# A change to a kernel

A Trainium2 kernel in raw Bass. Each change is traced through the code before it is run; then its result is given, and at the end why.

## The inputs

The reference program's inputs, by name, type and shape:

~~~text
x: float32 [1250, 512]
src: int32 [20000]
dst: int32 [20000]
edge_weight: float32 [20000]
node_vec1: float32 [1250, 1]
L0_gnn_W: float32 [512, 512]
L1_gnn_f_w1: float32 [64, 16]
L1_gnn_f_b1: float32 [16]
L1_gnn_f_w2: float32 [16, 16]
L1_gnn_f_b2: float32 [16]
L1_gnn_s1_w: float32 [4, 16, 512]
L1_gnn_s1_b: float32 [4, 512]
L1_gnn_b1_w: float32 [4, 16, 512]
L1_gnn_b1_b: float32 [4, 512]
L1_gnn_wq: float32 [4, 512, 512]
L1_gnn_bq: float32 [4, 512]
L1_gnn_wk: float32 [4, 512, 512]
L1_gnn_bk: float32 [4, 512]
L1_gnn_wv: float32 [4, 512, 512]
L1_gnn_bv: float32 [4, 512]
L1_gnn_wo: float32 [4, 512, 512]
L1_gnn_bo: float32 [4, 512]
L1_gnn_s2_w: float32 [4, 16, 512]
L1_gnn_s2_b: float32 [4, 512]
L1_gnn_b2_w: float32 [4, 16, 512]
L1_gnn_b2_b: float32 [4, 512]
L1_gnn_m_w1: float32 [4, 512, 512]
L1_gnn_m_b1: float32 [4, 512]
L1_gnn_m_w2: float32 [4, 512, 512]
L1_gnn_m_b2: float32 [4, 512]
L2_gnn_eps: float32 [1]
L2_gnn_W1: float32 [512, 512]
L2_gnn_b1: float32 [512]
L2_gnn_gamma1: float32 [512]
L2_gnn_beta1: float32 [512]
L2_gnn_W2: float32 [512, 512]
L2_gnn_b2: float32 [512]
L2_gnn_gamma2: float32 [512]
L2_gnn_beta2: float32 [512]
L3_gnn_Ws: float32 [8, 512, 64]
L3_gnn_Wb: float32 [8, 64]
L3_gnn_a_w: float32 [8, 128]
L3_gnn_a_b: float32 [8]
~~~

## The kernel

This version passes the check below. Parts that the changes do not touch are left out, as marked.

~~~python
from contextlib import ExitStack
import numpy as np
import concourse.bass as bass
from concourse import mybir
ALU = mybir.AluOpType
ACT = mybir.ActivationFunctionType
AX = mybir.AxisListType
F32 = mybir.dt.float32
F32R = mybir.dt.float32r
BF16 = mybir.dt.bfloat16
F16 = mybir.dt.float16
I32 = mybir.dt.int32
NODES, DIM, EDGES = 1250, 512, 20000
TILE = 125
TILES = NODES // TILE
# ... lines 16 to 18 left out
BANDS = -(-NODES // BAND)
# ... lines 20 to 27 left out
LAYERS1, HEADS1, HDIM1 = 4, 4, 128
COND, FREQS = 16, 32
HEADS3, HDIM3 = 8, 64
# ... lines 31 to 33 left out
    at = [start]
# ... lines 35 to 40 left out
def edge_bands(nc, fx, psum, src, dst, weight, count_rows, x):
    with ExitStack() as ctx:
        def sem(name):
            return ctx.enter_context(nc.semaphore(name))
# ... lines 45 to 66 left out
        row = place("band_span_rows", [1, 6, BANDS], F32)
# ... lines 68 to 76 left out
        own = sem("vector_setup_step")
# ... lines 78 to 95 left out
        def _(sp):
# ... lines 97 to 103 left out
            sp.dma_start(fx.nodes[0:TILE], x.rearrange("(t p) d -> p t d", p=TILE)).then_inc(x_loaded, 16)
# ... lines 105 to 120 left out
        def _(dve):
            steps = [0]
            def step(ins):
                steps[0] += 1
                ins.then_inc(own, 1)
                dve.wait_ge(own, steps[0])
# ... lines 127 to 137 left out
            for c, n in ((0, 128), (1, 32)):
                for e in range(2):
                    v.tensor_scalar(ext_b[0:n, e, c, :], ones[0:n, 0:BANDS], ext[0:n, e, c:c + 1], None,
                                    ALU.mult).then_inc(spread, 1)
# ... lines 142 to 145 left out
            step(v.tensor_scalar(up[:, 1, :], up_i[:, :], -1.0, float(ETILES), ALU.mult, ALU.add))
# ... lines 147 to 160 left out
            step(v.scalar_tensor_tensor(h[:, 1, :], low, band_at[0:BANDS, 1:2], h[:, 0, :], ALU.is_le, ALU.mult))
            step(v.tensor_tensor(h[:, 0, :], h[:, 1, :], up[0:BANDS, 1, :], ALU.mult))
            step(v.tensor_tensor(h[:, 2, :], h[:, 1, :], up[0:BANDS, 0, :], ALU.mult))
            step(v.tensor_reduce(span[0:BANDS, 2:3], h[:, 0, :], AX.X, ALU.max))
            step(v.tensor_reduce(span[0:BANDS, 3:4], h[:, 2, :], AX.X, ALU.max))
            step(v.tensor_scalar(span[0:BANDS, 2:3], span[0:BANDS, 2:3], -1.0, float(ETILES), ALU.mult, ALU.add))
            step(v.tensor_tensor(span[0:BANDS, 3:4], span[0:BANDS, 3:4], span[0:BANDS, 2:3], ALU.subtract))
            step(v.tensor_scalar(span[0:BANDS, 3:4], span[0:BANDS, 3:4], 1.0 / SETS, (SETS // 2) / SETS, ALU.mult, ALU.add))
            step(v.tensor_scalar(span[0:BANDS, 3:4], span[0:BANDS, 3:4], 12582912.0, None, ALU.add))
            step(v.tensor_scalar(span[0:BANDS, 1:2], span[0:BANDS, 3:4], -12582912.0, 1.0, ALU.add, ALU.max))
            step(v.tensor_scalar(span[0:BANDS, 3:4], span[0:BANDS, 1:2], -float(SETS), float(ETILES), ALU.mult, ALU.add))
            v.tensor_tensor(span[0:BANDS, 0:1], span[0:BANDS, 2:3], span[0:BANDS, 3:4], ALU.min).then_inc(spanned, 1)
            dve.wait_ge(spanned, 3)
            for k in range(2):
                step(v.tensor_copy(row[0:1, k, :], psum[0:1, 5 * BANK + 64 * k:5 * BANK + 64 * k + BANDS]))
            step(v.memset(row[0:1, 3, :], 1.0))
            step(v.tensor_tensor_scan(row[0:1, 4, :], row[0:1, 3, :], row[0:1, 1, :], 0.0, ALU.mult, ALU.add))
            step(v.tensor_tensor(row[0:1, 5, :], row[0:1, 4, :], row[0:1, 1, :], ALU.subtract))
            step(v.scalar_tensor_tensor(row[0:1, 2, :], row[0:1, 5, :], float(SETS), row[0:1, 0, :], ALU.mult, ALU.subtract))
            step(v.tensor_scalar(row[0:1, 2, :], row[0:1, 2, :], float(ETILES), None, ALU.add))
            step(v.tensor_copy(row_i[0:1, 0, :], row[0:1, 5, :]))
            step(v.tensor_copy(row_i[0:1, 1, :], row[0:1, 4, :]))
            step(v.tensor_copy(row_i[0:1, 2, :], row[0:1, 2, :]))
            v.memset(row[0:1, 3, :], 1.0).then_inc(ready, 1)
# ... lines 185 to 190 left out
            for b in range(BANDS):
                end, skew = load(dve, 1, b), load(dve, 2, b)
                with dve.Fori(begin, end) as n:
# ... lines 194 to 197 left out
                    for k in range(SETS):
# ... lines 199 to 205 left out
                        if k == 0:
                            dve.wait_ge(band_half, n + 1)
                            v.tensor_tensor(
# ... lines 209 to 211 left out
                                ALU.mult).then_inc(oh_ready, 1)
# ... lines 213 to 307 left out
SPLIT_ROWS, LOW_ROWS = 48, 32
UNIT3 = HDIM1 ** 0.5
BEND3 = 0.8 * UNIT3
class LastWeights:
    def __init__(self, nc):
        place = packer(nc, WORK_AT + TILES * DIM * 4)
        self.bias_a = place("score_bias_row", [128, HEADS3], F32)
# ... lines 315 to 322 left out
class Fixed:
    def __init__(self, nc):
# ... lines 325 to 333 left out
        self.moments = place("norm_moments", [128, 2, 2], F32)
        self.std = place("norm_std", [128, 2], F32)
        self.rstd = place("norm_rstd", [128, 2], F32)
        self.shift = place("norm_shift", [128, 2], F32)
        self.qkb = place("head_biases", [128, 3, LAYERS1 * HEADS1], F32)
        self.peak = place("row_peaks", [128, 2, 2], F32)
        self.mass = place("row_masses", [128, TILES, 3], F32)
        self.nodes = packer(nc, WORK_AT)("nodes", [128, TILES, DIM], F32)
        self.count_src = packer(nc, LOGS_AT)("counts", [128, TILES, WIDE], F32)
        self.count_dst = packer(nc, LOGS_AT)("counts_by_target", [128, TILES, WIDE], F32)
        self.before = packer(nc, HEADW_AT)("layer_input", [128, TILES, DIM], F32)
# ... lines 345 to 348 left out
        self.diagonal = place("diagonal", [128, TILE], F32)
ROW_PARTS = ((0, 112), (112, TILE))
def wait_apart(eng, fx, sem, value):
    eng.wait_ge(sem, value)
    eng.sem_inc(fx.passed, 1)
def norm_stats(dve, fx, at, rows, own, own_value, var_ready):
    dve.bn_stats(fx.stats[0:TILE, at, :], rows).then_inc(own, 1)
    wait_apart(dve, fx, own, own_value)
    dve.bn_aggr(fx.moments[0:TILE, at, :], fx.stats[0:TILE, at, :]).then_inc(var_ready, 1)
# ... lines 358 to 363 stand in the diff
    return dve.tensor_scalar(out, rows, fx.moments[0:TILE, at, 0:1], fx.rstd[0:TILE, at:at + 1],
                             ALU.subtract, ALU.mult)
def log_counts(dve, counts, logs, scale, ready, own, steps):
    steps[0] += 1
    dve.tensor_scalar(counts, counts, 0.0, MASKED, ALU.is_equal, ALU.mult).then_inc(own, 1)
    dve.wait_ge(own, steps[0])
    dve.scalar_tensor_tensor(counts, logs, scale, counts, ALU.mult, ALU.add).then_inc(ready, 1)
def first_layer(nc, fx, psum, log_rows, w0, noise, f_w1, f_b1, f_w2, f_b2, bq, bk, b1):
    with ExitStack() as ctx:
        def sem(name):
            return ctx.enter_context(nc.semaphore(name))
# ... lines 375 to 394 left out
        own = sem("noise_step")
# ... lines 396 to 407 left out
        var_ready = sem("variance_ready")
        std_ready = sem("std_ready")
        rstd_own = sem("rstd_step")
# ... lines 411 to 436 left out
        def _(dve):
            steps = [0]
            def step(ins):
                steps[0] += 1
                ins.then_inc(own, 1)
                dve.wait_ge(own, steps[0])
# ... lines 443 to 445 left out
            dve.tensor_scalar(lane[0:FREQS, 0:1], lane[0:FREQS, 3:4], 1.0, rate, ALU.add, ALU.mult)
            dve.tensor_scalar(lane[FREQS:, 0:1], lane[FREQS:, 3:4], 1.0 - FREQS, rate, ALU.add, ALU.mult)
# ... lines 448 to 452 left out
            step(dve.tensor_scalar(phase[:, :], phase[:, :], lane[:, 0:1], None, ALU.mult))
            step(dve.tensor_scalar(turns[:, :], phase[:, :], 0.5 / PI, lane[:, 1:2], ALU.mult, ALU.add))
            step(dve.tensor_scalar(turns[:, :], turns[:, :], 12582912.0, None, ALU.add))
            step(dve.tensor_scalar(turns[:, :], turns[:, :], -12582912.0, None, ALU.add))
            step(dve.scalar_tensor_tensor(phase[:, :], turns[:, :], -6.28125, phase[:, :], ALU.mult, ALU.add))
            step(dve.scalar_tensor_tensor(phase[:, :], turns[:, :], -(2 * PI - 6.28125), phase[:, :], ALU.mult, ALU.add))
# ... lines 459 to 463 left out
            for t in range(TILES):
                counts = fx.count_src[0:TILE, t, 0:NODES]
                dve.wait_ge(log_plain, t + 1)
                log_counts(dve, counts, logs[0:TILE, t % 2, :], HDIM1 ** 0.5, log_ready, own, steps)
            for i in range(TILES + 1):
                if i < TILES:
                    row = fx.nodes[0:TILE, i, :]
                    dve.wait_ge(prod, i + 1)
                    dve.scalar_tensor_tensor(row, psum[0:TILE, (6 + i % 2) * BANK:(7 + i % 2) * BANK], 0.0, row,
                                             ALU.max, ALU.add).then_inc(added, 1)
                    dve.wait_ge(added, i + 1)
                    norm_stats(dve, fx, i % 2, row, stat_own, i + 1, var_ready)
                if i >= 1:
                    row = fx.nodes[0:TILE, i - 1, :]
                    dve.wait_ge(std_ready, i)
                    norm_rows(dve, fx, (i - 1) % 2, row, row, rstd_own, i)
        @block.scalar
        def _(act):
# ... lines 482 to 484 left out
            nc.scalar.activation(inner[:, :], psum[0:COND, 3 * BANK:3 * BANK + NODES], ACT.Silu,
                                 bias=fb1[:, :]).then_inc(inner_ready, 1)
            act.wait_ge(cond_prod, 1)
            nc.scalar.activation(plain[:, :], psum[0:96, 3 * BANK:3 * BANK + NODES], ACT.Identity, bias=fb2[:, :]).then_inc(cond_ready, 1)
            for t in range(TILES):
                if t >= 2:
                    act.wait_ge(log_ready, t - 1)
                nc.scalar.activation(logs[0:TILE, t % 2, :], fx.count_src[0:TILE, t, 0:NODES], ACT.Ln,
                                     bias=fx.tiny[0:TILE, :]).then_inc(log_plain, 1)
# ... lines 494 to 497 left out
            for t in range(TILES):
                act.wait_ge(var_ready, t + 1)
                norm_std(nc, fx, t % 2, std_ready)
        @block.tensor
        def _(pe):
            def edge_sum(c):
                for k in range(TILES):
                    for a, z in CUTS:
                        mm = pe.matmul(psum[:, (c % 2) * 3 * BANK + a:(c % 2) * 3 * BANK + z],
                                       fx.nodes[0:TILE, k, c * 128:(c + 1) * 128], fx.weight_src[0:TILE, k, a:z],
# ... lines 508 to 538 left out
def second_layer(nc, fx, psum, spill, count_rows, next_eps, wq, wk, wv, wo, m1, m2, bv, bo, b2, s1, sb1, t1, tb1, s2, sb2, t2, tb2):
    with ExitStack() as ctx:
        def sem(name):
            return ctx.enter_context(nc.semaphore(name))
# ... lines 543 to 579 left out
        def sem(name):
            return ctx.enter_context(nc.semaphore("L1_" + name))
# ... lines 582 to 594 left out
        var_ready = sem("var_ready")
        std_ready = sem("std_ready")
        finish_own = sem("finish_own")
        rstd_own = sem("rstd_own")
        shift_ready = sem("norm_shift_ready")
        xn_ready = sem("normed_rows_ready")
        y_ready = sem("y_ready")
# ... lines 602 to 636 left out
        counts_loaded = sem("counts_loaded")
        eps_loaded = sem("next_eps_loaded")
        diagonal_own = sem("diagonal_step")
# ... lines 640 to 646 left out
        AFTER = TILES + 2
        HIDDEN_AT = {5: (0,), 6: (1,), 7: (2,), 8: (3,), 9: (4,), 10: (5,), 11: (6, 7), 12: (8,), 13: (9,)}
        PROJECT_AT = {AFTER + TILES: (0,), AFTER + TILES + 1: (1,), AFTER + TILES + 2: (2,), AFTER + TILES + 3: (3, 4, 5)}
        SPILLS = ((0, 4), (4, 8), (8, TILES))
        COUNT_PIECES = ((0, 2), (2, 6), (6, TILES))
        def bank(n):
            return psum[:, n * BANK:(n + 1) * BANK]
        def cols(t):
            return slice(t * TILE, (t + 1) * TILE)
        def norm_at(bp, s):
            if bp >= 0 and 0 <= s < TILES:
                return bp, 1, s
            if bp < LAYERS1 - 1 and 0 <= s - AFTER < TILES:
                return bp + 1, 0, s - AFTER
            return None
        def steps_of(bp, more):
            return range(0 if bp >= 0 else AFTER, AFTER + TILES + (more if bp < LAYERS1 - 1 else 0))
        def kept_rows(t):
            return early[0:TILE, t, :] if t < EARLY else fx.nodes[0:TILE, t, :]
# ... lines 666 to 686 left out
        def by_tile(rows):
            return rows.rearrange("p (d n) -> p d n", n=TILE)
        def row_scores(dve, scores, i, T, scale):
            p = fx.peak[0:TILE, T % 2]
            dve.tensor_tensor_reduce(prob[0:TILE, T % 2, :], scores, fx.count_src[0:TILE, i, 0:NODES], scale, MASKED,
                                     ALU.add, ALU.max, p[:, 0:1]).then_inc(scored, 1)
            dve.wait_ge(scored, T + 1)
            dve.tensor_scalar(p[:, 1:2], p[:, 0:1], MASKED * 1e-5, -1.0, ALU.max, ALU.mult).then_inc(peaked, 1)
        def row_mass(dve, i, T):
# ... lines 696 to 699 left out
            dve.reciprocal(m[:, 2:3], m[:, 1:2]).then_inc(inverted, 1)
        block = ctx.enter_context(nc.Block())
        @block.sync
        def _(sp):
# ... lines 704 to 711 left out
            def condition(b, mats, ph):
                if b > 0 or ph == 1:
                    sp.wait_ge(conds_ready, 2 * b + ph)
                for k, (w, bias) in enumerate(mats):
                    sp.dma_start(raw[0:COND, k, :], w[b:b + 1].rearrange("a c n -> (a c) n")).then_inc(raw_loaded, 16)
                    sp.dma_start(raw[COND:COND + 1, k, :], bias[b:b + 1, :]).then_inc(raw_loaded, 16)
# ... lines 718 to 721 left out
            def target_counts(k):
                t0, t1_ = COUNT_PIECES[k]
                if k == 0:
                    sp.wait_ge(scored, 40 * LAYERS1)
                    sp.wait_ge(fx.logs_kept, 32)
                by_tile = count_rows[0:NODES, :].rearrange("(t p) s -> p t s", p=TILE)
                for a, z in ROW_PARTS:
                    sp.dma_start(fx.count_dst[a:z, t0:t1_, 0:NODES], by_tile[a:z, t0:t1_]).then_inc(counts_loaded, 16)
            def block_inputs(b):
# ... lines 731 to 740 left out
                for t0, t1_ in SPILLS:
                    sp.wait_ge(x_done, 10 * b + t1_)
                    for a, z in ROW_PARTS:
                        sp.dma_start(spill[b].rearrange("(t p) d -> p t d", p=TILE)[a:z, t0:t1_], fx.nodes[a:z, t0:t1_]).then_inc(x_spilled, 16)
# ... lines 745 to 748 left out
            for b in range(LAYERS1):
# ... lines 750 to 776 left out
                for k, t in enumerate(range(EARLY, TILES, 2)):
                    for a, z in ROW_PARTS:
                        sp.dma_start(fx.nodes[a:z, t:t + 2], kept[a:z, t:t + 2]).then_inc(x_back[k], 16)
# ... lines 780 to 783 left out
                if b == LAYERS1 - 1:
# ... lines 785 to 790 left out
                if b == LAYERS1 - 1:
# ... lines 792 to 795 left out
                if b < LAYERS1 - 1:
                    block_inputs(b + 1)
            sp.wait_ge(mod_ready, 20 * LAYERS1)
            sp.wait_ge(conds_ready, 2 * LAYERS1)
# ... lines 800 to 803 left out
            for k in range(len(SPILLS)):
                sp.wait_ge(x_back[k], 32 * LAYERS1 + 32)
            sp.wait_ge(counts_loaded, 32 * len(COUNT_PIECES))
        @block.gpsimd
        def _(pool):
# ... lines 809 to 830 left out
            def between(bp):
                b = bp
                if b >= 0:
# ... lines 834 to 845 left out
                    def with_second_bias(t):
                        if t == 0:
                            pool.wait_ge(bias_loaded, 48 * b + 48)
                        pool.wait_ge(y_ready, 20 * b + 10 + t + 1)
                        nc.gpsimd.tensor_tensor(fx.nodes[0:TILE, t, :], fx.nodes[0:TILE, t, :], row_a[0:TILE, :],
# ... lines 851 to 854 left out
                    for i in range(4):
                        split(b, 16 + i, wa[0][:, i, :], wa[1][:, i, :])
                    for t in range(6, TILES):
                        with_output_bias(t)
                    for t in range(7):
                        with_second_bias(t)
                    pool.wait_ge(o_prod, 10 * b + 10)
                    for i in range(4):
# ... lines 863 to 868 stand in the diff
                        pool.wait_ge(x2_biased, 10 * b)
                    condition(b, 0)
                    if b > 0:
                        pool.wait_ge(h_prod, 10 * b)
                    for i in range(4):
                        split(b, i, wa[0][:, i, :], wa[1][:, i, :])
                    if b > 0:
# ... lines 876 to 889 left out
            for b in range(LAYERS1):
# ... lines 891 to 906 left out
            between(LAYERS1 - 1)
        @block.tensor
        def _(pe):
            def modulation(b, ph, t):
                L = 20 * b + 10 * ph + t
                pe.wait_ge(conds_ready, 2 * b + ph + 1)
                if L >= 1:
                    pe.wait_ge(y_ready, L)
# ... lines 915 to 917 left out
            def turn_rows(b, ph, t):
                L = 20 * b + 10 * ph + t
                pe.wait_ge(y_ready, L + 1)
                if L >= 2:
                    pe.wait_ge(y_low, L - 1)
# ... lines 923 to 985 left out
            def between(bp):
                for s in steps_of(bp, 4):
                    if bp >= 0 and s < TILES:
                        output_rows(bp, s)
                    if bp >= 0 and s >= AFTER and s - AFTER < TILES:
                        second_rows(bp, s - AFTER)
# ... lines 992 to 998 left out
                    if bp < LAYERS1 - 1:
                        if 0 <= s - AFTER - 4 < TILES:
                            value_rows(bp + 1, s - AFTER - 4)
                        for c in PROJECT_AT.get(s, ()):
                            project(bp + 1, 0, c)
            for b in range(LAYERS1):
# ... lines 1005 to 1047 left out
            between(LAYERS1 - 1)
        @block.scalar
        def _(act):
            def turned_high(b, ph, t):
                act.wait_ge(y_turned, 20 * b + 10 * ph + t + 1)
                nc.scalar.activation(y_h[:, :, cols(t)], bank(4 * (t % 2) + 2)[:, 0:4 * TILE].rearrange("p (c n) -> p c n", c=4),
                                     ACT.Copy).then_inc(y_high, 1)
            def std(b, ph, t):
                act.wait_ge(var_ready, 20 * b + 10 * ph + t + 1)
                norm_std(nc, fx, t % 2, std_ready)
            def normed(b, ph, t):
                act.wait_ge(shift_ready, 20 * b + 10 * ph + t + 1)
# ... lines 1060 to 1065 stand in the diff
                    act.wait_ge(conds_ready, 2 * b)
                    act.wait_ge(mod_ready, 20 * b)
                nc.scalar.activation(sw[64:96], raw[:, :, :], ACT.Copy).then_inc(cond_own, 1)
                nc.scalar.activation(sw[0:32], raw[:, :, :], ACT.Copy).then_inc(cond_own, 1)
            def projected_high(b, h, c):
                w, cut = projection_of(h, c)
                wait_apart(act, fx, proj_prod, 24 * b + 6 * h + c + 1)
                nc.scalar.activation(projected(h, c, 0), bank(projection_bank(h, c))[:, 0:CUTS[cut][1] - CUTS[cut][0]], ACT.Identity,
                                     bias=fx.qkb[:, w, HEADS1 * b + h:HEADS1 * b + h + 1]).then_inc(proj_high, 1)
            def hidden_rows(b, k):
# ... lines 1076 to 1078 left out
                for j in (2 * half, 2 * half + 1):
                    wait_apart(act, fx, h_prod, 10 * b + k + 1)
                    nc.scalar.activation(hidden[:, n % 2, j, :], bank(4 + half)[:, 256 * (j % 2):256 * (j % 2) + 250], ACT.Relu,
                                         bias=fx.qkb[:, 2, CHUNKS * b + j:CHUNKS * b + j + 1]).then_inc(h_rows, 1)
                if half == 1:
                    act.wait_ge(h_rows, 20 * b + 4 * n + 4)
                    nc.scalar.activation(y_h[:, :, 250 * n:250 * n + 250], hidden[:, n % 2], ACT.Copy).then_inc(h_high, 1)
            def between(bp):
                b = bp + 1
                if bp < 0:
                    condition_high(b)
# ... lines 1090 to 1095 stand in the diff
                        normed(*norm_at(bp, s - 1))
                    if norm_at(bp, s - 2):
                        turned_high(*norm_at(bp, s - 2))
                    if bp >= 0:
                        for k in HIDDEN_AT.get(s, ()):
                            hidden_rows(bp, k)
                    if b < LAYERS1:
                        if bp >= 0 and s == AFTER - 1:
                            condition_high(b)
                        t = s - AFTER - 5
                        if 0 <= t < TILES:
                            act.wait_ge(v_sum, 10 * b + t + 1)
                            if t == 0 and b > 0:
                                act.wait_ge(h_low, 5 * b)
                            nc.scalar.activation(v_h[0:TILE, t, :], vf[0:TILE, t % 2, :], ACT.Copy).then_inc(v_high, 1)
                        t = s - AFTER - 4
                        if 0 <= t < TILES:
                            act.wait_ge(v_prod, 10 * b + t + 1)
                            if t >= 2:
                                act.wait_ge(v_low, 10 * b + t - 1)
# ... lines 1116 to 1121 stand in the diff
                act.wait_ge(x_spilled, 96 * b + 96)
                def attended_high(c):
                    act.wait_ge(proj_prod, 24 * b + 24)
                    act.wait_ge(o_done, 40 * b + 10 * c + 10)
                    nc.scalar.activation(y_h[:, c, :], attended[:, c, :], ACT.Copy).then_inc(att_high, 1)
                def output_weights_high(i):
                    act.wait_ge(qk_done, 40 * b + 40)
                    act.wait_ge(stage_loaded[i % 2], 16 * (12 * b + i // 2 + 1))
                    nc.scalar.activation(wb[0][:, i - 12, :], stage[:, i % 2, :], ACT.Copy).then_inc(split_high, 1)
                def exponentials(h, i):
                    T = 40 * b + 10 * h + i
                    act.wait_ge(peaked, T + 1)
                    nc.scalar.activation(prob[0:TILE, T % 2, :], prob[0:TILE, T % 2, :], ACT.Exp,
                                         bias=fx.peak[0:TILE, T % 2, 1:2],
                                         accum_out=fx.mass[0:TILE, i, 0:1]).then_inc(exped, 1)
                def high_part(h, i):
# ... lines 1138 to 1141 left out
                    nc.scalar.activation(parts[0:TILE, T % 2, 0:TILES, 0:TILE], by_tile(prob[0:TILE, T % 2, :]), ACT.Copy,
                                         scale=fx.mass[0:TILE, i, 2:3]).then_inc(part_high, 1)
# ... lines 1144 to 1176 left out
            between(LAYERS1 - 1)
        @block.vector
        def _(dve):
            def stats(b, ph, t):
                L = 20 * b + 10 * ph + t
                norm_stats(dve, fx, t % 2, fx.nodes[0:TILE, t, :], stats_own, L + 1, var_ready)
            def scale(b, ph, t):
                L = 20 * b + 10 * ph + t
                k = slice(t % 2, t % 2 + 1)
                dve.wait_ge(std_ready, L + 1)
                dve.reciprocal(fx.rstd[0:TILE, k], fx.std[0:TILE, k]).then_inc(rstd_own, 1)
                dve.wait_ge(rstd_own, L + 1)
                dve.scalar_tensor_tensor(fx.shift[0:TILE, k], fx.moments[0:TILE, t % 2, 0:1], -1.0, fx.rstd[0:TILE, k],
                                         ALU.mult, ALU.mult).then_inc(shift_ready, 1)
            def finish(b, ph, t):
                L = 20 * b + 10 * ph + t
                dve.wait_ge(xn_ready, L + 1)
                if L >= 2:
                    dve.wait_ge(y_turned, L - 1)
                dve.wait_ge(mod_ready, L + 1)
                dve.scalar_tensor_tensor(yr[0:TILE, t % 2, :], bank(0)[0:TILE], 1.0, xn[0:TILE, t % 2, :],
                                         ALU.add, ALU.mult).then_inc(finish_own, 1)
                dve.wait_ge(finish_own, L + 1)
                dve.tensor_tensor(yr[0:TILE, t % 2, :], yr[0:TILE, t % 2, :], bank(1)[0:TILE],
                                  ALU.add).then_inc(y_ready, 1)
# ... lines 1202 to 1209 left out
                dve.scalar_tensor_tensor(projected(h, c, 1), bank(projection_bank(h, c))[:, 0:CUTS[cut][1] - CUTS[cut][0]],
                                         fx.qkb[:, w, HEADS1 * b + h:HEADS1 * b + h + 1], projected(h, c, 0).bitcast(F32),
                                         ALU.add, ALU.subtract).then_inc(proj_low, 1)
            def joined(t):
                row = fx.nodes[0:TILE, t, :]
                if t == 0:
                    dve.wait_ge(eps_loaded, 16)
# ... lines 1217 to 1237 stand in the diff
                dve.tensor_tensor(y_l[:, :, at], hidden[:, n % 2], y_h[:, :, at].bitcast(F32),
                                  ALU.subtract).then_inc(h_low, 1)
            def between(bp):
                for s in steps_of(bp, 5):
                    if norm_at(bp, s - 2):
                        finish(*norm_at(bp, s - 2))
                    if bp >= 0 and s < TILES:
                        dve.wait_ge(o_prod, 10 * bp + s + 1)
                        dve.wait_ge(x_biased, 10 * bp + s + 1)
                        if s < EARLY:
                            dve.wait_ge(o_done, 40 * bp + 40)
                        dve.tensor_tensor(fx.nodes[0:TILE, s, :], bank(4 * (s % 2) + 3)[0:TILE], kept_rows(s),
# ... lines 1250 to 1256 stand in the diff
                        dve.wait_ge(x2_biased, 10 * bp + t + 1)
                        dve.tensor_tensor(fx.nodes[0:TILE, t, :], bank(4 * (t % 2) + 3)[0:TILE], fx.nodes[0:TILE, t, :],
                                          ALU.add).then_inc(x_done, 1)
                        dve.wait_ge(x_done, 10 * bp + 10 + t + 1)
                        if bp == LAYERS1 - 1:
                            joined(t)
                    if norm_at(bp, s):
                        stats(*norm_at(bp, s))
                    if norm_at(bp, s - 1):
                        scale(*norm_at(bp, s - 1))
                    if norm_at(bp, s - 3):
                        turned_low(*norm_at(bp, s - 3))
                    if bp >= 0:
                        for k in HIDDEN_AT.get(s - 1, ()):
                            if k % 2 == 1:
                                hidden_low(bp, k // 2)
                    if bp < LAYERS1 - 1:
# ... lines 1274 to 1280 stand in the diff
                dve.wait_ge(x_spilled, 96 * b + 96)
                dve.wait_ge(v_low, 10 * b + 10)
                def attended_low(c):
                    dve.wait_ge(att_high, 13 * b + c + 1)
                    dve.tensor_tensor(y_l[:, c, :], attended[:, c, :], y_h[:, c, :].bitcast(F32),
                                      ALU.subtract).then_inc(att_low, 1)
                def last_attended_low(i):
# ... lines 1288 to 1293 left out
                def low_part(h, i):
# ... lines 1295 to 1298 left out
                    dve.scalar_tensor_tensor(parts[0:TILE, T % 2, TILES:2 * TILES, 0:TILE], by_tile(prob[0:TILE, T % 2, :]),
                                             fx.mass[0:TILE, i, 2:3], parts[0:TILE, T % 2, 0:TILES, 0:TILE],
                                             ALU.mult, ALU.subtract).then_inc(part_low, 1)
# ... lines 1302 to 1330 left out
            between(LAYERS1 - 1)
def third_layer(nc, fx, lw, psum, count_rows, log_rows, w1, b1, g1, be1, w2, b2, g2, be2, ws, wb, a_w, a_b):
    with ExitStack() as ctx:
        def sem(name):
            return ctx.enter_context(nc.semaphore("L2_" + name))
        counts = fx.count_dst
        place = packer(nc, TURNED_AT)
        plane = [place(f"batch_plane_{k}", [128, CHUNKS, NODES], F32) for k in range(2)]
        place = packer(nc, VALUES_AT)
        w = [place(f"batch_weight_{k}", [128, CHUNKS, DIM], F32) for k in range(2)]
        lanes = place("batch_vectors", [128, 6, CHUNKS], F32)
        stats = place("batch_stats", [128, 2, 3, 6], F32)
        moments = place("batch_moments", [128, 2, 2], F32)
        affine = place("batch_affine", [128, 2, 4], F32)
        weighted = place("score_vector_products", [128, DIM], F32)
        last_loaded, logs_loaded, blocks_loaded = sem("last_weights_loaded"), sem("logs_loaded"), sem("diagonal_blocks_loaded")
# ... lines 1347 to 1352 stand in the diff
        def region(c):
            return psum[:, (c % 2) * 3 * BANK:(c % 2) * 3 * BANK + NODES]
        def bank(n):
            return psum[:, n * BANK:(n + 1) * BANK]
        block = ctx.enter_context(nc.Block())
        @block.sync
        def _(sp):
            for k, v in enumerate((w1, w2)):
# ... lines 1361 to 1364 left out
            for c in range(CHUNKS):
                sp.dma_start(lw.w_sb[:, c, :].rearrange("p (h d) -> p h d", h=HEADS3),
                             ws[:, c * 128:(c + 1) * 128, :].rearrange("h p d -> p h d")).then_inc(last_loaded, 16)
            sp.dma_start(lw.row_b[:, :], wb.rearrange("(a h) d -> a (h d)", a=1).broadcast_to([128, DIM])).then_inc(last_loaded, 16)
            sp.dma_start(lw.bias_a[:, :], a_b.rearrange("(a h) -> a h", a=1).broadcast_to([128, HEADS3])).then_inc(last_loaded, 16)
            for k in range(2):
                sp.dma_start(lw.score_rows[:, k, :].rearrange("p (h d) -> p h d", h=HEADS3),
                             a_w[:, k * HDIM3:(k + 1) * HDIM3].unsqueeze(0).broadcast_to([128, HEADS3, HDIM3])).then_inc(last_loaded, 16)
# ... lines 1373 to 1377 left out
            for t in range(TILES):
                at = slice(t * TILE, (t + 1) * TILE)
# ... lines 1380 to 1385 left out
        def _(dve):
# ... lines 1387 to 1391 left out
            by_head = weighted[:, :].rearrange("p (h d) -> p h d", h=HEADS3)
            dve.wait_ge(last_loaded, 16 * (CHUNKS + 4))
            for k in range(2):
                own_heads = slice(k * HEADS3, (k + 1) * HEADS3)
                for c in range(CHUNKS):
                    score_step(dve.tensor_tensor(weighted[:, :], lw.w_sb[:, c, :], lw.score_rows[:, k, :], ALU.mult))
                    score_step(dve.tensor_reduce(lw.score_w[:, c, own_heads], by_head, AX.X, ALU.add))
                score_step(dve.tensor_tensor(weighted[:, :], lw.row_b[:, :], lw.score_rows[:, k, :], ALU.mult))
                score_step(dve.tensor_reduce(lw.score_b[:, own_heads], by_head, AX.X, ALU.add))
            score_step(dve.tensor_tensor(lw.score_b[:, 0:HEADS3], lw.score_b[:, 0:HEADS3], lw.bias_a[:, :], ALU.add))
            ways = 2 * HEADS3
            score_step(dve.tensor_scalar(lw.score_w[:, :, 0:HEADS3], lw.score_w[:, :, 0:HEADS3], BEND3, None, ALU.mult))
            score_step(dve.tensor_scalar(lw.score_b[:, 0:HEADS3], lw.score_b[:, 0:HEADS3], BEND3, None, ALU.mult))
# ... lines 1405 to 1408 left out
            def absent(t):
                dve.tensor_scalar(lw.mask[0:TILE, t, :], counts[0:TILE, t, 0:NODES], 0.0, MASKED, ALU.is_equal, ALU.mult)
            dve.wait_ge(w_loaded, 128)
            for n in range(2 * CHUNKS):
# ... lines 1413 to 1419 left out
                dve.bn_aggr(moments[:, at, :], stats[:, at].rearrange("p q s -> p (q s)")).then_inc(b_var, 1)
                dve.wait_ge(b_std, n + 1)
                f = affine[:, at]
                dve.reciprocal(f[:, 1:2], f[:, 0:1]).then_inc(b_own, 1)
                dve.wait_ge(b_own, 6 * n + 4)
                dve.tensor_tensor(f[:, 2:3], f[:, 1:2], lanes[:, 3 * k + 1, j:j + 1], ALU.mult).then_inc(b_own, 1)
                dve.wait_ge(b_own, 6 * n + 5)
                dve.tensor_tensor(f[:, 3:4], f[:, 2:3], moments[:, at, 0:1], ALU.mult).then_inc(b_own, 1)
# ... lines 1428 to 1432 left out
                    for t in range(2):
                        absent(2 * (n - n // CHUNKS) + t)
            for i in range(TILES + 1):
                if i < TILES:
                    row = fx.nodes[0:TILE, i, :]
                    dve.wait_ge(turned, i + 1)
                    dve.tensor_tensor(row, bank(6 + i % 2)[0:TILE], row, ALU.add).then_inc(added, 1)
# ... lines 1440 to 1448 stand in the diff
                act.wait_ge(prod, c + 1)
                nc.scalar.activation(plane[0][:, c, :], region(c), ACT.Copy).then_inc(copied, 1)
            act.wait_ge(w_loaded, 128)
            def apply(n):
                k, j = n // CHUNKS, n % CHUNKS
                u = plane[1 - k][:, j, :]
                act.wait_ge(b_var, n + 1)
                nc.scalar.activation(affine[:, n % 2, 0:1], moments[:, n % 2, 1:2], ACT.Sqrt, bias=fx.eps[:, :]).then_inc(b_std, 1)
                act.wait_ge(b_aff, n + 1)
                nc.scalar.activation(u, u, (ACT.Relu, ACT.Identity)[k], bias=affine[:, n % 2, 3:4],
                                     scale=affine[:, n % 2, 2:3]).then_inc(applied, 1)
            for n in range(2 * CHUNKS):
                k, j = n // CHUNKS, n % CHUNKS
                act.wait_ge(prod, CHUNKS + n + 1)
# ... lines 1463 to 1471 stand in the diff
                if c >= 2:
                    pe.wait_ge(copied, c - 1)
                for k in range(TILES):
                    for a, z in CUTS:
                        mm = pe.matmul(region(c)[:, a:z], fx.nodes[0:TILE, k, c * 128:(c + 1) * 128],
                                       counts[0:TILE, k, a:z], start=(k == 0), stop=(k == TILES - 1))
                mm.then_inc(prod, 1)
# ... lines 1479 to 1498 left out
def fourth_layer(nc, fx, lw, psum, out):
    with ExitStack() as ctx:
        def sem(name):
            return ctx.enter_context(nc.semaphore("L3_" + name))
        WAYS, AHEAD, HALF = 2 * HEADS3, 6, TILES // 2
        STEPS, WIDTH = TILES * HEADS3, HDIM3 + 1
        place = packer(nc, LOGS_AT)
        values = place("values_and_ones", [128, TILES, HEADS3, WIDTH], F32)
        pick = place("row_selector", [SPLIT_ROWS, WAYS, 128], F32R)
        row_pick = place("shift_row_selector", [TILES, TILES, 128], F32)
        rows = place("score_row_parts", [SPLIT_ROWS, NODES], F32R)
# ... lines 1510 to 1512 left out
        bend = place("source_bends", [128, TILES, HEADS3], F32)
        top = place("neighbour_peaks", [128, 2, TILES, 3], F32)
        reach = place("peak_scores", [128, 2, TILES], F32)
        shift = place("target_shifts", [128, 2, TILES], F32)
# ... lines 1517 to 1530 left out
        cols_ready = sem("score_columns_ready")
        v_prod, v_ready = sem("value_products"), sem("values_ready")
        source_spread, peaked = sem("source_scores_spread"), sem("neighbour_peaks")
        target_spread = sem("target_scores_spread")
        shift_own, shift_ready = sem("shift_step"), sem("shifts_ready")
        piece, piece_copied = sem("spread_pieces"), sem("spread_pieces_copied")
        offset_ready, scored, exped, pv = sem("offsets_ready"), sem("scored"), sem("exped"), sem("weighted")
        out_copied, back = sem("weighted_copied"), sem("weighted_turned_back")
# ... lines 1539 to 1544 stand in the diff
            return slice(t * TILE, (t + 1) * TILE)
        def region(n):
            return psum[:, n * BANK:n * BANK + NODES]
        PIECES = ((0, 500), (500, 1000), (1000, NODES))
        PEAKS = 3 * TILES
        PEAKS_AT = (0, 4, 7, 10, 14, 17, 20, 23, 26, 28, PEAKS)
        block = ctx.enter_context(nc.Block())
        @block.sync
        def _(sp):
            parts = ((0, HALF), (HALF, TILES - 2), (TILES - 2, TILES))
            for a, z in parts:
                sp.wait_ge(normed, z)
                sp.dma_start(out[a * TILE:z * TILE].rearrange("(t p) d -> p t d", p=TILE),
                             fx.nodes[0:TILE, a:z]).then_inc(stored, 16)
            sp.wait_ge(stored, 16 * len(parts))
        @block.gpsimd
        def _(pool):
            pool.memset(values[:, :, :, HDIM3:WIDTH], 1.0).then_inc(ones_set, 1)
            def join(h, k):
                pool.wait_ge(parted, 2 * h + k + 1)
                at = fx.nodes[0:TILE, k * HALF:(k + 1) * HALF, h * HDIM3:(h + 1) * HDIM3]
# ... lines 1566 to 1576 left out
            for k in range(2):
                join(HEADS3 - 1, k)
        @block.vector
        def _(dve):
# ... lines 1581 to 1587 left out
            at = slice(LOW_ROWS, SPLIT_ROWS)
            dve.wait_ge(rows_high, 1)
            dve.scalar_tensor_tensor(rows[at, :], region(3)[at], bias_col[at, 0:1], rows[at, :].bitcast(F32),
# ... lines 1591 to 1593 left out
            dve.tensor_copy(column[0:TILE, :, HEADS3:WAYS], by_tile[:, :, HEADS3:WAYS]).then_inc(cols_ready, 1)
            dve.tensor_scalar(column[0:TILE, :, 0:HEADS3], by_tile[:, :, 0:HEADS3], 1.0 / BEND3, None, ALU.mult).then_inc(cols_ready, 1)
            dve.wait_ge(cols_ready, 2)
            dve.tensor_scalar(bend[0:TILE], column[0:TILE, :, HEADS3:WAYS], -BEND3, None, ALU.mult).then_inc(cols_ready, 1)
# ... lines 1598 to 1607 left out
            def shift_of(h):
                r, w = reach[0:TILE, h % 2, :], shift[0:TILE, h % 2, :]
                own = column[0:TILE, :, h:h + 1].rearrange("p t k -> p (t k)")
# ... lines 1611 to 1613 left out
                dve.scalar_tensor_tensor(r, r, MASKED * 1e-5, own, ALU.max, ALU.add).then_inc(shift_own, 1)
                dve.wait_ge(shift_own, 3 * h + 2)
                dve.scalar_tensor_tensor(r, r, 0.2, r, ALU.mult, ALU.max).then_inc(shift_own, 1)
                dve.wait_ge(shift_own, 3 * h + 3)
                dve.scalar_tensor_tensor(w, own, 0.2, r, ALU.mult, ALU.subtract).then_inc(shift_ready, 1)
# ... lines 1619 to 1622 left out
            def out_part(h, k):
# ... lines 1624 to 1626 left out
                dve.tensor_scalar(m, view[:, :, HDIM3:WIDTH].rearrange("p t d -> p (t d)"), 1e-30, None, ALU.max).then_inc(part_own, 1)
                dve.wait_ge(part_own, 2 * n + 1)
                dve.reciprocal(v, m).then_inc(part_own, 1)
                dve.wait_ge(part_own, 2 * n + 2)
                if h >= 1:
                    dve.wait_ge(joined, n - 1)
                dve.tensor_tensor(part[0:TILE, k], view[:, :, 0:HDIM3], v.unsqueeze(2).broadcast_to([TILE, HALF, HDIM3]),
                                  ALU.mult).then_inc(parted, 1)
# ... lines 1635 to 1645 left out
            for T in range(STEPS):
# ... lines 1647 to 1654 left out
                if j == TILES - 6 and h < HEADS3 - 1:
# ... lines 1656 to 1659 left out
                if g < HEADS3:
                    for n in range(PEAKS_AT[at], PEAKS_AT[at + 1]):
                        peaks(g, n)
            for k in range(2):
                out_part(HEADS3 - 1, k)
            for i in range(TILES + 1):
                if i < TILES:
                    if i % HALF == 0:
# ... lines 1668 to 1676 stand in the diff
                act.wait_ge(turned, t + 1)
                nc.scalar.activation(x_t[:, :, cols(t)], bank(6 + t % 2)[:, 0:4 * TILE].rearrange("p (c n) -> p c n", c=4),
                                     ACT.Copy).then_inc(x_copied, 1)
            act.wait_ge(bias_ready, 1)
            act.wait_ge(setup_prod, 2)
            nc.scalar.activation(rows[:, :], region(3)[0:SPLIT_ROWS], ACT.Identity, bias=bias_col[:, 0:1]).then_inc(rows_high, 1)
            def shift_turned(h):
                act.wait_ge(piece, 4 * h + 1)
                nc.scalar.activation(shift_t[:, :], bank(7)[0:TILES, 0:TILE], ACT.Copy, scale=UNIT3).then_inc(piece_copied, 1)
# ... lines 1686 to 1698 left out
            for T in range(STEPS):
                h, j = T // TILES, T % TILES
                act.wait_ge(scored, T + 1)
                nc.scalar.activation(prob[0:TILE, T % 4, :], prob[0:TILE, T % 4, :], ACT.Exp,
                                     bias=column[0:TILE, j, HEADS3 + h:HEADS3 + h + 1], scale=1.0 / UNIT3).then_inc(exped, 1)
                if j == 0 and h >= 1:
                    copy_out(h - 1)
                if h < HEADS3 - 1:
                    if j == 4:
                        shift_turned(h + 1)
# ... lines 1709 to 1717 stand in the diff
                if t >= 2:
                    pe.wait_ge(x_copied, t - 1)
                for c in range(CHUNKS):
                    mm = pe.transpose(bank(6 + t % 2)[:, cols(c)], fx.nodes[0:TILE, t, c * 128:(c + 1) * 128],
                                      fx.ident[0:TILE, 0:TILE])
                mm.then_inc(turned, 1)
            pe.matmul(bank(2)[0:SPLIT_ROWS, 0:2], lw.score_b[0:1, :], fx.ones[0:1, 0:2], start=True, stop=True).then_inc(setup_prod, 1)
# ... lines 1725 to 1736 left out
            def spread_sources(h, k):
# ... lines 1738 to 1740 left out
                pe.matmul(bank(6)[:, 0:z - a], pick[:, HEADS3 + h, :], rows[:, a:z], start=True, stop=True).then_inc(source_spread, 1)
            def spread_targets(h):
                if h >= 1:
                    pe.wait_ge(scored, TILES * h)
                for a, z in CUTS:
                    mm = pe.matmul(region(3)[:, a:z], pick[:, h, :], rows[:, a:z], start=True, stop=True)
                mm.then_inc(target_spread, 1)
            def shift_turned(h):
# ... lines 1749 to 1754 left out
                pe.wait_ge(shift_ready, h + 1)
                pe.transpose(bank(7)[0:TILES, 0:TILE], shift[0:TILE, h % 2, :], fx.ident[0:TILE, 0:TILE]).then_inc(piece, 1)
# ... lines 1757 to 1763 left out
            def turn_back(h, k):
                pe.wait_ge(out_copied, h + 1)
                if k == 0:
                    pe.wait_ge(piece_copied, 4 * min(h + 2, HEADS3))
# ... lines 1768 to 1785 left out
            for t in range(TILES):
                mm = pe.matmul(bank(7)[0:TILE, t * WAYS:(t + 1) * WAYS], rows[:, cols(t)], fold[:, :], start=True, stop=True)
# ... lines 1788 to 1802 left out
            for T in range(STEPS):
# ... lines 1804 to 1807 left out
                if g < HEADS3 and at in (0, 3, 6):
                    spread_sources(g, at // 3)
                if h < HEADS3 - 1:
# ... lines 1811 to 1819 left out
            for k in range(2):
                turn_back(HEADS3 - 1, k)
# ... lines 1822 to 1827 left out
def graph_network(nc, t, out):
    fx = Fixed(nc)
    lw = LastWeights(nc)
    psum = nc.alloc_psum_tensor("psum", [128, 8 * BANK], F32)
    spill = nc.dram_tensor("block_inputs_kept", [LAYERS1, NODES, DIM], F32, kind="Internal").ap()
# ... lines 1833 to 1861 left out
~~~

## The check

Each version is built for the chip and then run in the instruction-level simulator with its race detector on. The run must end, and the outputs must be finite and agree with the reference within bounds. A version can fail by a data race, a semaphore race, a deadlock, NaN or inf, wrong values, a read of memory that it has not written, or a refusal by the build. The simulator fills memory that was never written with NaN and refuses most reads of bytes that still belong to an earlier tile.

## Change 1, to the kernel above

~~~diff
--- before.py
+++ after.py
@@ -358,6 +358,15 @@
 def norm_std(nc, fx, at, std_ready):
     nc.scalar.activation(fx.std[0:TILE, at:at + 1], fx.moments[0:TILE, at, 1:2], ACT.Sqrt,
                          bias=fx.eps[0:TILE, :]).then_inc(std_ready, 1)
+def norm_scales(dve, fx, at, own, own_value, shift_ready):
+    k = slice(at, at + 1)
+    dve.reciprocal(fx.rstd[0:TILE, k], fx.std[0:TILE, k]).then_inc(own, 1)
+    dve.wait_ge(own, own_value)
+    dve.scalar_tensor_tensor(fx.shift[0:TILE, k], fx.moments[0:TILE, at, 0:1], -1.0, fx.rstd[0:TILE, k],
+                             ALU.mult, ALU.mult).then_inc(shift_ready, 1)
+def norm_scaled(nc, fx, at, rows, normed):
+    k = slice(at, at + 1)
+    nc.scalar.activation(rows, rows, ACT.Identity, bias=fx.shift[0:TILE, k], scale=fx.rstd[0:TILE, k]).then_inc(normed, 1)
 def norm_rows(dve, fx, at, out, rows, own, own_value):
     dve.reciprocal(fx.rstd[0:TILE, at:at + 1], fx.std[0:TILE, at:at + 1]).then_inc(own, 1)
     dve.wait_ge(own, own_value)
@@ -863,6 +872,12 @@
                         split(b, 20 + i, wb[0][:, i, :], wb[1][:, i, :])
                     for t in range(7, TILES):
                         with_second_bias(t)
+                    if b == LAYERS1 - 1:
+                        pool.wait_ge(diagonal_own, 2)
+                        pool.wait_ge(counts_loaded, 32 * len(COUNT_PIECES))
+                        for t in range(TILES):
+                            at = fx.count_dst[0:TILE, t, t * TILE:(t + 1) * TILE]
+                            nc.gpsimd.tensor_tensor(at, at, fx.diagonal[0:TILE, :], ALU.add).then_inc(diagonal_own, 1)
                 b = bp + 1
                 if b < LAYERS1:
                     if b > 0:
@@ -1060,6 +1075,9 @@
                 nc.scalar.activation(xn[0:TILE, t % 2, :], fx.nodes[0:TILE, t, :], ACT.Identity,
                                      bias=fx.shift[0:TILE, t % 2:t % 2 + 1],
                                      scale=fx.rstd[0:TILE, t % 2:t % 2 + 1]).then_inc(xn_ready, 1)
+            def joined_normed(t):
+                act.wait_ge(shift_ready, 20 * LAYERS1 + t + 1)
+                norm_scaled(nc, fx, t % 2, fx.nodes[0:TILE, t, :], y_ready)
             def condition_high(b):
                 act.wait_ge(raw_loaded, 128 * b + 64)
                 if b > 0:
@@ -1090,6 +1108,8 @@
                 for s in steps_of(bp, 5):
                     if b == LAYERS1 and s >= AFTER:
                         std(b, 0, s - AFTER)
+                        if s > AFTER:
+                            joined_normed(s - AFTER - 1)
                     if norm_at(bp, s):
                         std(*norm_at(bp, s))
                     if norm_at(bp, s - 1):
@@ -1116,6 +1136,8 @@
                             nc.scalar.activation(vf[0:TILE, t % 2, :], bank(4 + t % 2)[0:TILE], ACT.Copy).then_inc(v_copied, 1)
                         for c in PROJECT_AT.get(s, ()):
                             projected_high(b, 0, c)
+                if b == LAYERS1:
+                    joined_normed(TILES - 1)
             for b in range(LAYERS1):
                 between(b - 1)
                 act.wait_ge(v_low, 10 * b + 10)
@@ -1217,21 +1239,17 @@
                     dve.tensor_scalar(fx.factor[:, 1:2], fx.factor[:, 0:1], 1.0, None, ALU.add).then_inc(diagonal_own, 1)
                     dve.wait_ge(diagonal_own, 1)
                     dve.tensor_scalar(fx.diagonal[:, :], fx.ident[:, 0:TILE], fx.factor[:, 1:2], None, ALU.mult).then_inc(diagonal_own, 1)
-                    dve.wait_ge(diagonal_own, 2)
-                    dve.wait_ge(counts_loaded, 32 * len(COUNT_PIECES))
                 for k, (t0, _) in enumerate(SPILLS):
                     if t == t0:
                         dve.wait_ge(x_back[k], 32 * LAYERS1 + 32)
                 dve.tensor_tensor(row, row, fx.before[0:TILE, t, :], ALU.add).then_inc(residual, 1)
                 dve.wait_ge(residual, 10 * LAYERS1 + t + 1)
                 stats(LAYERS1, 0, t)
-                at = fx.count_dst[0:TILE, t, t * TILE:(t + 1) * TILE]
-                dve.tensor_tensor(at, at, fx.diagonal[0:TILE, :], ALU.add).then_inc(diagonal_own, 1)
-            def joined_normed(t):
+            def joined_scales(t):
                 L = 20 * LAYERS1 + t
-                row = fx.nodes[0:TILE, t, :]
-                dve.wait_ge(std_ready, L + 1)
-                norm_rows(dve, fx, t % 2, row, row, rstd_own, L + 1).then_inc(y_ready, 1)
+                if t >= 2:
+                    dve.wait_ge(y_ready, L - 1)
+                scale(LAYERS1, 0, t)
             def hidden_low(b, n):
                 at = slice(250 * n, 250 * n + 250)
                 dve.wait_ge(h_high, 5 * b + n + 1)
@@ -1250,7 +1268,7 @@
                                           ALU.add).then_inc(residual, 1)
                         dve.wait_ge(residual, 10 * bp + s + 1)
                     if bp == LAYERS1 - 1 and s > AFTER:
-                        joined_normed(s - AFTER - 1)
+                        joined_scales(s - AFTER - 1)
                     if bp >= 0 and s >= AFTER and s - AFTER < TILES:
                         t = s - AFTER
                         dve.wait_ge(m_prod, 10 * bp + t + 1)
@@ -1274,7 +1292,7 @@
                         for c in PROJECT_AT.get(s - 1, ()):
                             projected_low(bp + 1, 0, c)
                 if bp == LAYERS1 - 1:
-                    joined_normed(TILES - 1)
+                    joined_scales(TILES - 1)
             dve.wait_ge(x_done, TILES)
             for b in range(LAYERS1):
                 between(b - 1)
@@ -1347,6 +1365,7 @@
         score_own = sem("score_weights_step")
         w_loaded, stat_own, var_ready = sem("weights_loaded"), sem("stats_step"), sem("variance_ready")
         std_ready, rstd_own, normed = sem("std_ready"), sem("rstd_step"), sem("nodes_normed")
+        shift_ready = sem("norm_shift_ready")
         prod, copied = sem("products"), sem("products_copied")
         b_own, b_var, b_std, b_aff = sem("batch_step"), sem("batch_variance"), sem("batch_std"), sem("batch_affine_ready")
         applied, turned, added = sem("batch_applied"), sem("turned_back"), sem("output_added")
@@ -1440,9 +1459,10 @@
                     dve.wait_ge(added, i + 1)
                     norm_stats(dve, fx, i % 2, row, stat_own, i + 1, var_ready)
                 if i >= 1:
-                    row = fx.nodes[0:TILE, i - 1, :]
                     dve.wait_ge(std_ready, i)
-                    norm_rows(dve, fx, (i - 1) % 2, row, row, rstd_own, i).then_inc(normed, 1)
+                    if i >= 3:
+                        dve.wait_ge(normed, i - 2)
+                    norm_scales(dve, fx, (i - 1) % 2, rstd_own, i, shift_ready)
         @block.scalar
         def _(act):
             for c in range(CHUNKS):
@@ -1463,9 +1483,13 @@
                 nc.scalar.activation(plane[1 - k][:, j, :], region(n), ACT.Identity,
                                      bias=lanes[:, 3 * k, j:j + 1]).then_inc(copied, 1)
                 apply(n)
-            for t in range(TILES):
-                act.wait_ge(var_ready, t + 1)
-                norm_std(nc, fx, t % 2, std_ready)
+            for t in range(TILES + 1):
+                if t < TILES:
+                    act.wait_ge(var_ready, t + 1)
+                    norm_std(nc, fx, t % 2, std_ready)
+                if t >= 1:
+                    act.wait_ge(shift_ready, t)
+                    norm_scaled(nc, fx, (t - 1) % 2, fx.nodes[0:TILE, t - 1, :], normed)
         @block.tensor
         def _(pe):
             for c in range(CHUNKS):
@@ -1539,6 +1563,7 @@
         part_own, parted, joined = sem("part_or_row_scale_step"), sem("parts_ready"), sem("nodes_joined")
         stat_own, var_ready, std_ready = sem("stats_step"), sem("variance_ready"), sem("std_ready")
         normed = sem("normed")
+        norm_ready = sem("norm_shift_ready")
         def bank(n):
             return psum[:, n * BANK:(n + 1) * BANK]
         def cols(t):
@@ -1668,9 +1693,10 @@
                         dve.wait_ge(joined, 2 * HEADS3 - 1 + i // HALF)
                     norm_stats(dve, fx, i % 2, fx.nodes[0:TILE, i, :], stat_own, i + 1, var_ready)
                 if i >= 1:
-                    row = fx.nodes[0:TILE, i - 1, :]
                     dve.wait_ge(std_ready, i)
-                    norm_rows(dve, fx, (i - 1) % 2, row, row, part_own, 4 * HEADS3 + i).then_inc(normed, 1)
+                    if i >= 3:
+                        dve.wait_ge(normed, i - 2)
+                    norm_scales(dve, fx, (i - 1) % 2, part_own, 4 * HEADS3 + i, norm_ready)
         @block.scalar
         def _(act):
             for t in range(TILES):
@@ -1709,9 +1735,13 @@
                     if j in (5, 6, 7):
                         shift_piece(h + 1, j - 5)
             copy_out(HEADS3 - 1)
-            for t in range(TILES):
-                act.wait_ge(var_ready, t + 1)
-                norm_std(nc, fx, t % 2, std_ready)
+            for t in range(TILES + 1):
+                if t < TILES:
+                    act.wait_ge(var_ready, t + 1)
+                    norm_std(nc, fx, t % 2, std_ready)
+                if t >= 1:
+                    act.wait_ge(norm_ready, t)
+                    norm_scaled(nc, fx, (t - 1) % 2, fx.nodes[0:TILE, t - 1, :], normed)
         @block.tensor
         def _(pe):
             for t in range(TILES):
~~~

### Trace

1. Hunks in order.
   - New helpers `norm_scales` (reciprocal, then shift, on the vector engine) and `norm_scaled` (in-place ScalarE Identity). They touch `fx.rstd`, `fx.shift`, `fx.moments`, `fx.std`.
   - Pool in the second layer: ten diagonal adds on `fx.count_dst`, waiting on `diagonal_own` and `counts_loaded`.
   - ScalarE in the second layer: `joined_normed(t)`, which writes `fx.nodes` and increments `y_ready`; called for s > AFTER and once after the loop.
   - Vector in the second layer: two waits and the diagonal add removed; `joined_normed` becomes `joined_scales`.
   - Third layer: semaphore `shift_ready`; the vector tail uses `norm_scales`, and the ScalarE tail runs TILES + 1 trips.
   - Fourth layer: the same with `norm_ready`, `part_own` and `normed`.

2. Pool diagonal. The vector engine writes `fx.diagonal` with the second increment of `diagonal_own`, after its own wait for 1. Pool waits for 2 and only then adds its ten increments (3 to 12). Can a pool increment satisfy either wait? No: the wait for 1 precedes the instruction giving 2, and pool starts at 2. The wait `counts_loaded` >= 32 * 3 = 96 is the full total of three pieces by two row parts at 16 each, so every DMA byte has landed.

3. Pool operands. `at` is [125, 125] F32 in SBUF, and so is `fx.diagonal[0:TILE, :]`; both are legal for GpSimd. The ten outputs sit in different `t` planes, so no pool instruction reads what another core wrote in an earlier one. The vector engine no longer touches `count_dst` or reads `fx.diagonal` here, so its two removed waits protect nothing that remains. The adds happen once, guarded by `b == LAYERS1 - 1`.

4. Does pool block something by waiting? The waits come after `with_second_bias(9)`, and for bp = 3 no `b < LAYERS1` branch follows. The `x2_biased` increments needed by the vector engine therefore precede the new waits. `joined(0)` needs nothing that lies behind pool's new waits, so `diagonal_own` reaches 2. The counts DMAs were already awaited by the vector engine at `joined(0)`, so they do not depend on anything later there. No cycle.

5. Who orders the adds before the third layer reads `counts = fx.count_dst`? The reads are in a new `nc.Block()`. The removed vector adds had a `diagonal_own` increment that no printed line awaited either, so the handover rests on the end of the block, which covers every engine's stream. The lines around that border are printed without any per-engine exception.

6. `y_ready` now has two writers. Vector `finish` gives 1 to 80 (L from 0 to 79); ScalarE gives 81 to 90. Could ScalarE's increment stand in for one of the first 80? ScalarE runs `turned_high(3,1,9)` at s = 11, waiting `y_turned` >= 80. PE's `turn_rows` waits `y_ready` >= L + 1 = 80 before producing that last turn. `joined_normed(0)` comes at s = 13 on the same ScalarE stream, so all 80 vector increments happened before number 81. Waits for at most 80, such as pool's `20 * b + 10 + t + 1`, can be met only by vector increments. Closed.

7. Second-layer counts. With bp = 3, `steps_of` gives s = 0..21, AFTER = 12. ScalarE:
   - s = 12: `std(4,0,0)`.
   - s = 13: `std(4,0,1)`, then `joined_normed(0)` waiting `shift_ready` >= 81.
   - s = 21: `std(4,0,9)`, `joined_normed(8)`; after the loop `joined_normed(9)` waiting 90.

   Vector: s = 12 does stats 0; s = 13 does `joined_scales(0)` and then stats 1; s = 21 does `joined_scales(8)` and stats 9; after the loop `joined_scales(9)`. The eight earlier phases give 80 `shift_ready` increments, so 81 is tile 0's.

8. Slots in that tail. `scale(4,0,2)` overwrites `rstd` and `shift` slot 0, read by `joined_normed(0)`. Its guard is `y_ready` >= L - 1 = 81, exactly tile 0's increment. For t = 9 the guard is 88, tile 7. For t = 0 and 1 the former readers are `normed(3,1,8)` and `normed(3,1,9)`; `finish` waited `xn_ready` 79 and 80 before. Closed.

9. `fx.std`: `std(4,0,2)` at s = 14 writes slot 0, last read by the reciprocal of tile 0. ScalarE waited `shift_ready` >= 81 at s = 13, and that increment follows the `rstd_own` wait. `fx.moments`: stats 2 at s = 14 follows `joined_scales(1)`, which waited `std_ready` 82, so ScalarE's read of tile 0's variance is over. The shift operation's own read of slot 0 precedes the aggregation on the vector FIFO, with the `stats_own` wait between them.

10. In-place rows. `joined_normed(t)` writes `fx.nodes` tile t after `shift_ready`, which follows `std_ready`, `var_ready`, `bn_stats` completion and the `residual` wait. Pool's work on the tile ended before `x_done` through `x2_biased`. Pool may still bias tile 9 while ScalarE writes tile 0; these are disjoint columns. Closed.

11. Liveness: `joined_scales(2)` at s = 15 needs `y_ready` 81 from ScalarE s = 13, which needs `shift_ready` 81 from vector s = 13 and `var_ready` 82 from stats 1 in the same step. Last: `joined_scales(9)` needs 88 from ScalarE s = 20. ScalarE's `std(4,0,9)` needs stats 9 at vector s = 21, which precedes `joined_scales(9)`. It ends.

12. Third layer. Vector i = 1: stats 1, wait `std_ready` 1, scales 0. i = 3: stats 3, wait `std_ready` 3, wait `normed` 1, scales 2 into slot 0; `normed` 1 is the tile 0 reader. i = 10: `std_ready` 10, `normed` 8, scales 9. ScalarE t = 0: `std` 0. t = 2: `var_ready` 3, `std` 2, `shift_ready` 2, tile 1. t = 10: `shift_ready` 10, tile 9. The `std` write at t = 2 comes after `shift_ready` 1, so the reciprocal of tile 0 is done. Neither stream waits ahead of the other.

13. Fourth layer. `norm_scales` increments `part_own` once and waits `4 * HEADS3 + i` = 33 to 42, the same count as `norm_rows` gave (32 from `out_part`). The slot guards match step 12. The output DMAs wait `normed` 5, 8, 10; the increment is now attached to the ScalarE write itself, in tile order on a strict FIFO. `norm_ready` is distinct from the attention `shift_ready`.

14. Values. Identity gives x * rstd + (-mean * rstd), the same normalisation as subtract then multiply. The Trainium skill ("ScalarE: Activation LUTs") says scale and bias may be per-partition pointers and form one fused multiply-add, computed in fp32. `fx.shift` is [128, 2] and is written before each read.

15. Weighing. No fault is established. The riskiest new access is ScalarE's read of `rstd`/`shift` against the overwrite two tiles later, closed by `dve.wait_ge(y_ready, L - 1)` and `dve.wait_ge(normed, i - 2)`. Next is the second writer of `y_ready`, closed by the `y_turned` wait in `turned_high`. The forecast is that the version passes.

Verdict before the run: it passes the check (chance of passing: 91 in 100).

### Result

The version passed the check. It also gave the right result on a Trainium2 chip.

## Why change 1 passed

A near version failed with a data race:

~~~text
RaceCondition: Single-core race (core 0)
READ(norm_rstd_56) without proper synchronization with prior op WRITE(norm_rstd_56) which is DVE instruction #3121, but this READ is only synchronized with DVE instructions through #3120.
Prior Instruction I-33544 : DVE Reciprocal wait:S[L3_std_ready]>=1 out=[dt.float32@norm_rstd_56_set:[[2, 125], [1, 1]]] in=[dt.float32@norm_std_55_set:[[2, 125], [1, 1]]]  update:S[L3_part_or_row_scale_step]++1
[cut]
~~~

From that version to this one:

~~~diff
--- before.py
+++ after.py
@@ -1564,5 +1564,5 @@
         stat_own, var_ready, std_ready = sem("stats_step"), sem("variance_ready"), sem("std_ready")
         normed = sem("normed")
-        shift_ready = sem("norm_shift_ready")
+        norm_ready = sem("norm_shift_ready")
         def bank(n):
             return psum[:, n * BANK:(n + 1) * BANK]
@@ -1697,5 +1697,5 @@
                     if i >= 3:
                         dve.wait_ge(normed, i - 2)
-                    norm_scales(dve, fx, (i - 1) % 2, part_own, 4 * HEADS3 + i, shift_ready)
+                    norm_scales(dve, fx, (i - 1) % 2, part_own, 4 * HEADS3 + i, norm_ready)
         @block.scalar
         def _(act):
@@ -1741,5 +1741,5 @@
                     norm_std(nc, fx, t % 2, std_ready)
                 if t >= 1:
-                    act.wait_ge(shift_ready, t)
+                    act.wait_ge(norm_ready, t)
                     norm_scaled(nc, fx, (t - 1) % 2, fx.nodes[0:TILE, t - 1, :], normed)
         @block.tensor
~~~

The fragile place is the ScalarE tail of `fourth_layer`. It reads `fx.rstd` and `fx.shift` for tile t - 1 after `act.wait_ge(norm_ready, t)`. That wait proves tile t - 1's scales only if count t cannot be reached without the t-th `norm_scales`.

The function already binds `shift_ready` to `sem("shifts_ready")`. `shift_of(h)` increments it once per head, and the tensor engine awaits `pe.wait_ge(shift_ready, h + 1)`, up to 8. The near version bound the same name again, to `sem("norm_shift_ready")`, before any of these functions ran. One semaphore then served both uses and stood at 8 when the tail began, so the ScalarE waits for 1 to 8 could pass before the matching scales were written.

The message fits. The prior op is the Reciprocal into `norm_rstd` after `L3_std_ready` >= 1, which is tile 0 in slot 0. The unsynchronised read is likely ScalarE's `scale=fx.rstd[0:TILE, k]` for tile 0, since the message does not print the reader.

With `norm_ready` separate, count t comes only from the t-th `norm_scales`, whose shift instruction follows the wait on the reciprocal. The deciding rule comes from the code: a wait orders a read only when its count cannot be reached without the producer. The message confirms it.

The trace in hindsight. The forecast was right. The deciding step is 13, in its clause that `norm_ready` is "distinct from the attention `shift_ready`". It is stated without the count that makes it matter: 8 increments from attention would satisfy the tail's waits for 1 to 8. Step 15 ranked the slot overwrite and the second writer of `y_ready` as riskiest and left this place out. The pass agrees with the slot guards of steps 8 and 12 and with the `y_ready` argument of step 6. Step 5 rests on the end of a block; the run reports no race there.

To carry over. When a change adds a semaphore to a function that already has many, check that its Python name is not already bound there, and count what else increments the object that each new wait reads.
